# GpSimd scratch writes that space out the indirect scatters of the expert phase

A Trainium2 kernel in raw Bass, reviewed for correctness before it was run.

## The reference

~~~python
import numpy as np
import jax
import jax.numpy as jnp
def _softmax(x, axis=-1):
    return jax.nn.softmax(x, axis=axis)
def _gelu(x):
    return jax.nn.gelu(x, approximate=True)
def _silu(x):
    return jax.nn.silu(x)
def _sigmoid(x):
    return jax.nn.sigmoid(x)
def _layernorm(x, axis=-1, eps=1e-05):
    m = jnp.mean(x, axis=axis, keepdims=True)
    v = jnp.var(x, axis=axis, keepdims=True)
    return (x - m) / jnp.sqrt(v + eps)
def _scatter_add(tgt, idx, src, axis=0):
    return tgt.at[idx].add(src)
def _segment_sum(src, seg, n):
    return jax.ops.segment_sum(src, seg, n)
kernel_name = 'mk_seq_postln_d1_jaxref_r8_f984d6'
def setup_inputs(seed: int=0):
    np.random.seed(seed)
    _w = jnp.asarray
    def _L0_attn_setup():
        import jax, jax.numpy as jnp
        import numpy as np
        B, T, C = (2, 256, 128)
        NH = 16
        HD = C // NH
        def build_alibi_bias(n_head, max_len):
            slopes = jnp.arange(1, n_head + 1, dtype=jnp.float32) / n_head
            ar = jnp.arange(max_len, dtype=jnp.float32)
            return slopes[:, None, None] * (ar[None, None, :] - ar[None, :, None])
        key = jax.random.key(seed)
        ks = jax.random.split(key, 7)
        s = 0.02
        return {'x': jax.random.normal(ks[0], (B, T, C), dtype=jnp.float32), 'q_w': jax.random.normal(ks[1], (C, C), dtype=jnp.float32) * s, 'q_b': jnp.zeros((C,), dtype=jnp.float32), 'kv_w': jax.random.normal(ks[2], (C, 2 * C), dtype=jnp.float32) * s, 'kv_b': jnp.zeros((2 * C,), dtype=jnp.float32), 'o_w': jax.random.normal(ks[3], (C, C), dtype=jnp.float32) * s, 'o_b': jnp.zeros((C,), dtype=jnp.float32)}
    _L0_attn_in = _L0_attn_setup()
    def _L0_ffn_setup():
        import jax, jax.numpy as jnp
        import numpy as np
        TOP_K = 2
        def _ffn(x, gw, uw, dw):
            return jax.nn.silu(x @ gw.T) * (x @ uw.T) @ dw.T
        key = jax.random.key(seed)
        ks = jax.random.split(key, 8)
        w = lambda k, shape: jax.random.normal(k, shape, jnp.float32) * 0.02
        return dict(x=jax.random.normal(ks[0], (4, 256, 128), jnp.float32), gate_w=w(ks[1], (8, 128)), expert_gate=w(ks[2], (8, 352, 128)), expert_up=w(ks[3], (8, 352, 128)), expert_down=w(ks[4], (8, 128, 352)), shared_gate=w(ks[5], (352, 128)), shared_up=w(ks[6], (352, 128)), shared_down=w(ks[7], (128, 352)))
    _L0_ffn_in = _L0_ffn_setup()
    _d = {'L0_attn_x': _L0_attn_in['x'], 'L0_attn_q_w': _L0_attn_in['q_w'], 'L0_attn_q_b': _L0_attn_in['q_b'], 'L0_attn_kv_w': _L0_attn_in['kv_w'], 'L0_attn_kv_b': _L0_attn_in['kv_b'], 'L0_attn_o_w': _L0_attn_in['o_w'], 'L0_attn_o_b': _L0_attn_in['o_b'], 'L0_ffn_gate_w': _L0_ffn_in['gate_w'], 'L0_ffn_expert_gate': _L0_ffn_in['expert_gate'], 'L0_ffn_expert_up': _L0_ffn_in['expert_up'], 'L0_ffn_expert_down': _L0_ffn_in['expert_down'], 'L0_ffn_shared_gate': _L0_ffn_in['shared_gate'], 'L0_ffn_shared_up': _L0_ffn_in['shared_up'], 'L0_ffn_shared_down': _L0_ffn_in['shared_down']}
    _x0 = _d['L0_attn_x']
    _d['L0_attn_x'] = jax.random.normal(jax.random.fold_in(jax.random.key(seed), 1), (16, 512, 128), dtype=_x0.dtype)
    del _x0
    return _d
def reference(L0_attn_x, L0_attn_q_w, L0_attn_q_b, L0_attn_kv_w, L0_attn_kv_b, L0_attn_o_w, L0_attn_o_b, L0_ffn_gate_w, L0_ffn_expert_gate, L0_ffn_expert_up, L0_ffn_expert_down, L0_ffn_shared_gate, L0_ffn_shared_up, L0_ffn_shared_down):
    def _L0_attn_ref(x, q_w, q_b, kv_w, kv_b, o_w, o_b):
        import jax, jax.numpy as jnp
        import numpy as np
        B, T, C = (2, 256, 128)
        NH = 16
        HD = C // NH
        def build_alibi_bias(n_head, max_len):
            slopes = jnp.arange(1, n_head + 1, dtype=jnp.float32) / n_head
            ar = jnp.arange(max_len, dtype=jnp.float32)
            return slopes[:, None, None] * (ar[None, None, :] - ar[None, :, None])
        Bx, Tx, Cx = x.shape
        q = (x @ q_w + q_b).reshape(Bx, Tx, NH, HD).transpose(0, 2, 1, 3)
        kv = (x @ kv_w + kv_b).reshape(Bx, Tx, 2, NH, HD).transpose(2, 0, 3, 1, 4)
        k, v = (kv[0], kv[1])
        att = jnp.einsum('bhqd,bhkd->bhqk', q, k) * (1.0 / np.sqrt(HD))
        att = att + build_alibi_bias(NH, Tx)[None]
        causal = jnp.tril(jnp.ones((Tx, Tx), dtype=bool))
        att = jnp.where(causal[None, None], att, -jnp.inf)
        att = jax.nn.softmax(att, axis=-1)
        y = jnp.einsum('bhqk,bhkd->bhqd', att, v)
        y = y.transpose(0, 2, 1, 3).reshape(Bx, Tx, Cx)
        return y @ o_w + o_b
    def _L0_ffn_ref(x, gate_w, expert_gate, expert_up, expert_down, shared_gate, shared_up, shared_down):
        import jax, jax.numpy as jnp
        import numpy as np
        TOP_K = 2
        def _ffn(x, gw, uw, dw):
            return jax.nn.silu(x @ gw.T) * (x @ uw.T) @ dw.T
        B, S, H = x.shape
        xf = x.reshape(-1, H)
        T = xf.shape[0]
        E = expert_gate.shape[0]
        shared = _ffn(xf, shared_gate, shared_up, shared_down)
        logits = xf @ gate_w.T
        probs = jax.nn.softmax(logits, axis=-1)
        topw, topi = jax.lax.top_k(probs, TOP_K)
        topw = topw / (topw.sum(-1, keepdims=True) + 1e-20)
        comb = jnp.zeros((T, E), xf.dtype).at[jnp.arange(T)[:, None], topi].add(topw)
        def body(acc, ws):
            gw, uw, dw, wcol = ws
            return (acc + _ffn(xf, gw, uw, dw) * wcol[:, None], None)
        routed, _ = jax.lax.scan(body, jnp.zeros_like(xf), (expert_gate, expert_up, expert_down, comb.T))
        return (shared + routed).reshape(B, S, H)
    x = L0_attn_x
    x = _layernorm(x + _L0_attn_ref(x, L0_attn_q_w, L0_attn_q_b, L0_attn_kv_w, L0_attn_kv_b, L0_attn_o_w, L0_attn_o_b), axis=-1)
    x = _layernorm(x + _L0_ffn_ref(x, L0_ffn_gate_w, L0_ffn_expert_gate, L0_ffn_expert_up, L0_ffn_expert_down, L0_ffn_shared_gate, L0_ffn_shared_up, L0_ffn_shared_down), axis=-1)
    return x
_drawn_inputs = setup_inputs
def setup_inputs(seed=0):
    import zlib
    import numpy as np
    out = dict(_drawn_inputs(seed))
    spreads = {'L0_attn_q_b': (0.0, 0.8), 'L0_attn_kv_b': (0.0, 0.351), 'L0_attn_o_b': (0.0, 0.1)}
    factors = {'L0_attn_q_w': 8.0,
     'L0_ffn_gate_w': 8.0,
     'L0_ffn_expert_gate': 8.0,
     'L0_ffn_expert_up': 8.0,
     'L0_ffn_expert_down': 8.0,
     'L0_ffn_shared_gate': 5.908,
     'L0_ffn_shared_up': 5.853,
     'L0_ffn_shared_down': 5.877}
    for name, (base, spread) in spreads.items():
        noise = np.random.default_rng([zlib.crc32(name.encode()), seed]).standard_normal(out[name].shape)
        drawn = base * np.exp(spread * noise) if base else spread * noise
        out[name] = jnp.asarray(drawn.astype(out[name].dtype))
    for name, factor in factors.items():
        out[name] = (out[name] * factor).astype(out[name].dtype)
    return out
~~~

## The kernel before

This version passed the check below.

Parts that the change does not touch are left out, as marked.

~~~python
from contextlib import ExitStack
import concourse.bass as bass
import numpy as np
from concourse import mybir
F32 = mybir.dt.float32
BF16 = mybir.dt.bfloat16
F32R = mybir.dt.float32r
I32 = mybir.dt.int32
U16 = mybir.dt.uint16
ALU = mybir.AluOpType
ACT = mybir.ActivationFunctionType
AX = mybir.AxisListType
P = 128
B, T, C = 16, 512, 128
NH, HD = 16, 8
QT = T // P
NTILE = B * QT
QUAD = 4
NQUAD = NH // QUAD
UNITS = 10
SB, MB = 3, 3
SEQ_UNITS = NQUAD * UNITS
MAXB = 40
PARTS = 3
ROW_TILES, ROWS, SLOTS = 2, 64, 8
Q_PARTS = (0, 1, 2, 0, 1, 0)
K_PARTS = (0, 0, 0, 1, 1, 2)
LOADS = 2 * ROW_TILES * len(Q_PARTS)
PROD = len(Q_PARTS) * HD
BIAS_ROWS = 4
MAX_ROW = PROD + BIAS_ROWS
CUT_ROW = MAX_ROW + PARTS
CUT = 64
STACKS = 3
STACK_ROWS_IN = 16 * 2 * ROW_TILES
VW = 32
SCALE = 1.0 / float(np.sqrt(HD))
NEG = -1.0e38
EPS = 1e-5
# ... lines 40 to 99 left out
KEY_TILES = (0, 1, 3, 2)
NEEDS = (QUAD, 2 * QUAD, 2 * QUAD, UNITS)
# ... lines 102 to 110 left out
MAX_AT = (10, 20, 30, 0)
JOBS = (("xt", "q", "k", "qr", "kr"), ("y0", "y1", "y2", "y3", "v"), ("yn", "o", "ln", "x1t"), ("m", "mr", "lg"))
# ... lines 113 to 127 left out
ROUTE_AT = 9
SCATTER_AT = (10, 13)
READERS = {
# ... lines 131 to 136 left out
STAGE = {"xt": 2, "q": 2, "k": 2, "qr": 2, "kr": 2, "v": 1, "m": 1, "mr": 1, "yn": -1, "o": -1, "ln": -1, "x1t": -1, "lg": -1,
         "rt": 0, "y0": -1, "y1": -1, "y2": -1, "y3": -1}
BANK_ORDER = [j for g in range(NQUAD) for j in plan(g) if j in READERS]
# ... lines 140 to 151 left out
NE = 8
F = 352
FCH = [(j, min(P, F - j)) for j in range(0, F, P)]
NCH = len(FCH)
TURN = 4
CHUNKS = 2
CT = NTILE // CHUNKS
GROUPS = CHUNKS * NE
CSLOT = -(-(2 * CT + NE - 1) // TURN) * TURN
NSLOT = CHUNKS * CSLOT
RW = C + 1
# ... lines 163 to 259 left out
def attention(nc, io, dram, keep):
    with ExitStack() as ctx:
        def sb(name, shape, dt=F32):
            return ctx.enter_context(nc.sbuf_tensor(name, shape, dt))
        def ps(name, cols=T):
            return ctx.enter_context(nc.psum_tensor(name, [P, cols], F32))
        def sem(name):
            return ctx.enter_context(nc.semaphore(name))
# ... lines 268 to 317 left out
        S = {n: sem(n) for n in names}
        x_loaded = [S["x_loaded0"], S["x_loaded1"]]
        CONSTS, CONSTS_READY = 16 * 5, 5
# ... lines 321 to 719 left out
                                          ALU.subtract).then_inc(S["m_rest"], 1)
                    elif name[0] == "y" and name[1] != "n":
                        i = int(name[1])
                        dve.wait_ge(S["y_ps"], st.at(-1, 4, i + 1))
                        if i == 0 and not st.first(-1):
                            dve.wait_ge(S["ynT_ps"], st.at(-2, 1, 1))
                        if i or not st.first(-1):
                            dve.wait_ge(S["y_normed"], st.at(-1, 8, 2 * i))
                        view = misc[:].rearrange("p (h c) -> p h c", c=VW)
                        dve.reciprocal(rsum[:].unsqueeze(2), view[:, :, HD:HD + 1]).then_inc(S["y_normed"], 1)
                        dve.wait_ge(S["y_normed"], st.at(-1, 8, 2 * i + 1))
                        dve.tensor_tensor(ynorm[:, i], view[:, :, 0:HD], rsum[:].unsqueeze(2).to_broadcast([P, NH, HD]),
                                          ALU.mult).then_inc(S["y_normed"], 1)
                    elif name == "o":
                        dve.wait_ge(S["o_ps"], st.at(-1, 1, 1))
                        dve.wait_ge(S["res_biased"], st.at(-1, 1, 1))
                        if not st.first(-1):
                            dve.wait_ge(S["ln_done"], st.at(-2, 12, 12))
                            dve.wait_ge(S["x1T_ps"], st.at(-2, 1, 1))
                            dve.wait_ge(S["x1_kept"], st.at(-2, 1, 1))
                        dve.tensor_tensor(x1_tiles[:].rearrange("p i c -> p (i c)"), misc[:],
                                          xres[:].rearrange("p i c -> p (i c)"), ALU.add).then_inc(S["z_ready"], 1)
                        dve.wait_ge(S["z_ready"], st.at(-1, 1, 1))
                        for i in range(QT):
                            dve.bn_stats(stats[:, i, :], x1_tiles[:, i, :]).then_inc(S["ln_done"], 1)
                        dve.wait_ge(S["ln_done"], st.at(-1, 12, 4))
                        dve.sem_inc(S["stats_passed"], 1)
                        for i in range(QT):
                            dve.bn_aggr(mean_var[:, i, :], stats[:, i, :]).then_inc(S["ln_done"], 1)
                    elif name == "ln":
                        dve.wait_ge(S["rstd_ready"], st.at(-1, 2, 2))
                        for i in range(QT):
                            dve.tensor_scalar(x1_tiles[:, i, :], x1_tiles[:, i, :], mean_var[:, i, 0:1], rstd[:, i:i + 1],
                                              ALU.subtract, ALU.mult).then_inc(S["ln_done"], 1)
                    elif name == "rt":
                        for _ in range(8):
                            next(route, None)
                    elif name == "lg":
                        dve.wait_ge(S["lg_ps"], st.at(-1, 1, 1))
                        dve.tensor_copy(keep["logits"][:, bass.ds((st.number - 1) * QT, QT), :],
                                        misc[:, 0:QT * 8].rearrange("p (i e) -> p i e", e=8)).then_inc(S["logits_kept"], 1)
                route = routing(dve, S, keep, 0, misc)
                def route_some(st, n):
                    if st.number == ROUTE_AT:
                        if n == 0:
                            dve.wait_ge(S["logits_kept"], CT // QT)
                            dve.wait_ge(S["late_loaded"], 96)
                            dve.wait_ge(S["routing_set"], 2)
                        if n < 12 or n >= 30:
                            next(route, None)
                def take_max(st, n):
                    dve.wait_ge(S["max_ready"], st.at(max_stage(n), MAXB, n + 1))
                    tile, slot = place_of(max_blocks(n)[0][0])
                    h = tile * SLOTS + slot
                    if n % 10 < 2 * QUAD:
                        out = (maxA if n % 10 < QUAD else maxB)[:, h, :].unsqueeze(1)
                    else:
                        out = maxC[:, h:h + 2, :]
                    dve.tensor_reduce(out.rearrange("p a b -> p (a b)"), maxed[st.at(max_stage(n), MAXB, n) % MB][:].rearrange("p (j t) -> p j t", t=P),
                                      AX.X, ALU.max).then_inc(S["max_taken"], 1)
                    if n < MAXB - 1:
                        return
                    dve.wait_ge(S["max_taken"], st.at(1, MAXB, MAXB))
                    if not st.first(1):
                        dve.wait_ge(S["m_ps"], st.at(0, 1, 1))
                    for i, src in ((3, maxA[:]), (2, maxB[:, :, 0:3]), (1, maxC[:])):
                        dve.tensor_reduce(rowmax[:, :, i:i + 1].rearrange("p h i -> p (h i)"), src, AX.X,
                                          ALU.max).then_inc(S["rowmax_ready"], 1)
                    dve.tensor_copy(rowmax[:, :, 0:1], maxB[:, :, 3:4]).then_inc(S["rowmax_ready"], 1)
                def body(st):
                    at = [0]
                    for g in range(NQUAD):
                        for item in plan(g):
                            if item.startswith("max") and st.has(max_stage(int(item[3:]))):
                                if item == "max0" and not st.first(2):
                                    dve.wait_ge(S["rowmax_ready"], st.at(1, 4, 4))
                                take_max(st, int(item[3:]))
                                at[0] += 1
                                route_some(st, at[0] - 1)
                            elif item in STAGE and has_job(st.number, item):
                                job(st, item)
                steps(dve, body)
def routing_constants():
    before = bf16_bits(np.triu(np.ones((P, P), np.float32), 1))
    rank = np.arange(NE, 0, -1, dtype=np.float32)
    slot_row = np.repeat(np.arange(NSLOT, dtype=np.float32) % CSLOT * P, NE - 1).reshape(NSLOT, NE - 1)
    token = np.arange(NTILE, dtype=np.float32)[None, :] % CT * P + np.arange(P, dtype=np.float32)[:, None]
    ids = np.stack([2 * token + 1, 2 * token + 2], axis=1)
    return before, rank, slot_row, ids
SHARED, ROUTED = "shared", "routed"
LOAD, TURNED, HIDDEN, DOWN = 5, 2, -2, -3
NORM_LAG = 3
HELD = 6
PARTED = NCH * CT // QT
KINDS = [SHARED] * PARTED + [ROUTED] * NSLOT + [SHARED] * PARTED
WHICH = [*range(PARTED), *range(NSLOT), *range(PARTED, 2 * PARTED)]
STEPS = range(-LOAD, len(KINDS) - DOWN + NORM_LAG + 14)
MIX = ((PARTED + CSLOT + 4, 2), (PARTED + NSLOT + 5, 1))
SPLIT_AT = 8
PACE = 7
def tile_at(at):
    return (KINDS[at], WHICH[at]) if 0 <= at < len(KINDS) else (None, None)
def part_at(at, parts):
    kind, n = tile_at(at)
    if kind != SHARED:
        return None, None
    group, part = divmod(n, NCH)
    return (group, part) if part in parts else (None, None)
def mixed_at(step, lag):
    for chunk, (first, every) in enumerate(MIX):
        turn, rest = divmod(step - first, every)
        if rest == 0 and 0 <= turn - lag < CT:
            return chunk * CT + turn - lag
    return None
def experts(nc, io, dram, keep):
    with ExitStack() as ctx:
        def sb(name, shape, dt=F32):
            return ctx.enter_context(nc.sbuf_tensor("e_" + name, shape, dt))
        def ps(name):
            return ctx.enter_context(nc.psum_tensor("e_" + name, [P, T], F32))
        def sem(name):
            return ctx.enter_context(nc.semaphore("e_" + name))
        x1, logits, top, place_i = keep["x1"], keep["logits"], keep["top"], keep["place_i"]
        ident = sb("ident", [P, P])
        slot_row = sb("slot_row", [1, NSLOT, NE - 1])
        raw = sb("raw", [P, NE, 2, F])
        w_in = sb("w_in", [P, NE + 1, 2, 2, F], F32R)
        w_down = sb("w_down", [P, NE, NCH, C])
        shared_in, shared_down = keep["shared_in"], keep["shared_down"]
        expo = sb("expo", [P, NTILE, NE])
        ratio = sb("ratio", [P, NTILE])
        norm = sb("norm", [P, NTILE])
        prob = [sb("prob_best", [P, NTILE]), sb("prob_second", [P, NTILE])]
        weight = [sb("weight_best", [P, NTILE]), sb("weight_second", [P, NTILE])]
        past = sb("past", [1, NSLOT, NE - 1])
        expert_f = sb("expert_f", [1, NSLOT])
        expert_i = sb("expert_i", [1, NSLOT], I32)
        xs = sb("xs", [P, TURN, RW])
        row_i = sb("row_i", [P, NSLOT], I32)
        prefix = sb("prefix", [P, T])
        xT = [sb(f"xT{n}", [P, 2, P], F32R) for n in range(3)]
        gate = [sb(f"gate{n}", [P, T]) for n in range(2)]
        hid = [sb(f"hid{n}", [P, T]) for n in range(3)]
        group_in = [sb(f"group_in{n}", [P, T]) for n in range(2)]
        group_x = [sb(f"group_x{n}", [P, 2, T], F32R) for n in range(2)]
        hT = [sb(f"hT{n}", [P, NCH * P]) for n in range(2)]
        after_raw = raw[:].rearrange("p e w f -> p (e w f)")[:, 0:5 * TURN * C].rearrange("p (n c) -> p n c", c=C)
        ys = after_raw[:, 0:TURN]
        picked = after_raw[:, TURN:3 * TURN].rearrange("p (s n) c -> p s n c", n=2)
        mixed = after_raw[:, 3 * TURN:4 * TURN]
        result = after_raw[:, 4 * TURN:5 * TURN]
        stats = sb("stats", [P, TURN, 6])
        mean_var = sb("mean_var", [P, TURN, 2])
        var_eps = sb("var_eps", [P, TURN])
        minus_half = sb("minus_half", [P, 1])
        rstd = sb("rstd", [P, TURN])
        gate_ps = [ps(f"gate_ps{n}") for n in range(2)]
        up_ps = [ps(f"up_ps{n}") for n in range(2)]
        x_ps = [ps(f"x_ps{n}") for n in range(2)]
        h_ps, y_ps = ps("h_ps"), ps("y_ps")
        group_ps = [h_ps, y_ps]
        names = """const_loaded experts_loaded const_set weight_kept weight_rest routed chosen prefix_ps prefix_kept placed places
            exponents exponents_done weighted experts_set ids_set x_scattered row_ready x_ready xT_kept xT_rest gate_ready up_ready
            silu_done hid_done h_ready hT_kept y_ready y_taken half_set mix_half mixed stats_taken aggregated stats_ready
            rstd_ready result_ready group_kept group_rest group_ready group_taken""".split()
        S = {n: sem(n) for n in names}
        group_loaded = [sem(f"group_loaded{n}") for n in range(2)]
        xs_loaded = [sem(f"xs_loaded{n}") for n in range(TURN)]
        y_stored = [[sem(f"y{c}_stored{n}") for n in range(TURN)] for c in range(CHUNKS)]
        picked_in = [sem(f"picked_in{n}") for n in range(TURN)]
        out_stored = [sem(f"out_stored{n}") for n in range(TURN)]
        CONSTS, EXPERTS_IN = 16 * 2, 16 * 4
        STORED = 16 * (CSLOT // TURN)
        def split_at(step):
            return divmod(step - SPLIT_AT, 2) if 0 <= step - SPLIT_AT < 2 * NE else None
        with nc.Block() as block:
            @block.vector
            def _(dve):
                for n in range(3):
                    dve.memset(hid[n][:, F:], 0.0).then_inc(S["const_set"], 1)
                def keep_rest(e, w):
                    dve.wait_ge(S["weight_kept"], 2 * ((e + 1) % (NE + 1)) + w + 1)
                    whole = shared_in[:, w, :] if e == NE else raw[:, e, w, :]
                    dve.tensor_tensor(w_in[:, e, w, 1, :], whole, w_in[:, e, w, 0, :].bitcast(F32),
                                      ALU.subtract).then_inc(S["weight_rest"], 1)
                for w in range(2):
                    keep_rest(NE, w)
                route = routing(dve, S, keep, 1, prefix)
                while next(route) != "top":
                    pass
                dve.wait_ge(S["routed"], 7)
                by_expert = [P, NTILE, NE]
                dve.tensor_tensor(expo[:], logits[:], top[0][:].unsqueeze(2).to_broadcast(by_expert),
                                  ALU.subtract).then_inc(S["exponents"], 1)
                dve.tensor_tensor(ratio[:], top[1][:], top[0][:], ALU.subtract).then_inc(S["exponents"], 1)
                def weigh():
                    dve.wait_ge(S["exponents_done"], 2)
                    dve.tensor_reduce(norm[:], expo[:], AX.X, ALU.add).then_inc(S["weighted"], 1)
                    yield
                    dve.wait_ge(S["weighted"], 1)
                    dve.reciprocal(prob[0][:], norm[:]).then_inc(S["weighted"], 1)
                    yield
                    dve.wait_ge(S["weighted"], 2)
                    dve.tensor_tensor(prob[1][:], ratio[:], prob[0][:], ALU.mult).then_inc(S["weighted"], 1)
                    yield
                    dve.wait_ge(S["weighted"], 3)
                    dve.tensor_tensor(norm[:], prob[0][:], prob[1][:], ALU.add).then_inc(S["weighted"], 1)
                    yield
                    dve.wait_ge(S["weighted"], 4)
                    dve.tensor_scalar(norm[:], norm[:], 1e-20, None, ALU.add).then_inc(S["weighted"], 1)
                    yield
                    dve.wait_ge(S["weighted"], 5)
                    dve.reciprocal(norm[:], norm[:]).then_inc(S["weighted"], 1)
                    yield
                    dve.wait_ge(S["weighted"], 6)
                    for n in range(2):
                        dve.tensor_tensor(weight[n][:], prob[n][:], norm[:], ALU.mult).then_inc(S["weighted"], 1)
                    yield
                def choose_experts():
                    dve.wait_ge(S["const_loaded"], CONSTS)
                    for c in range(CHUNKS):
                        s = slice(c * CSLOT, (c + 1) * CSLOT)
                        dve.tensor_tensor(past[:, s, :], slot_row[:, s, :],
                                          keep["ends"][0:1, c, 0:NE - 1].unsqueeze(1).to_broadcast([1, CSLOT, NE - 1]),
                                          ALU.is_ge).then_inc(S["experts_set"], 1)
                        yield
                    dve.wait_ge(S["experts_set"], 2)
                    dve.tensor_reduce(expert_f[:], past[:], AX.X, ALU.add).then_inc(S["experts_set"], 1)
                    yield
                    dve.wait_ge(S["experts_set"], 3)
                    dve.tensor_copy(expert_i[:], expert_f[:]).then_inc(S["experts_set"], 1)
                    yield
                weighing, choosing = weigh(), choose_experts()
                for step in STEPS:
                    kind, n = tile_at(step)
                    if kind:
                        dve.wait_ge(S["silu_done"], step + 1)
                        dve.wait_ge(S["up_ready"], step + 1)
                        kind_before, n_before = tile_at(step - len(hid))
                        if kind_before == ROUTED:
                            dve.wait_ge(S["h_ready"], n_before + 1)
                        elif kind_before == SHARED:
                            dve.wait_ge(S["group_ready"], n_before + 1)
                        rows, cols = (slice(0, FCH[n % NCH][1]), T) if kind == SHARED else (slice(0, P), F)
                        dve.tensor_tensor(hid[step % len(hid)][rows, 0:cols], gate[step % 2][rows, 0:cols],
                                          up_ps[step % 2][rows, 0:cols], ALU.mult).then_inc(S["hid_done"], 1)
                    kind, n = tile_at(step + TURNED)
                    if kind == ROUTED:
                        x = xT[n % len(xT)]
                        dve.wait_ge(S["xT_kept"], n + 1)
                        dve.tensor_tensor(x[:, 1, :], x_ps[n % 2][:, 0:P], x[:, 0, :].bitcast(F32),
                                          ALU.subtract).then_inc(S["xT_rest"], 1)
                        dve.tensor_scalar(row_i[:, n:n + 1], xs[:, n % TURN, C:RW], -1.0, None,
                                          ALU.add).then_inc(S["row_ready"], 1)
                    group, part = part_at(step + DOWN, (NCH - 1,))
                    if group is not None:
# ... lines 976 to 1119 left out
                            pe.wait_ge(S["hT_kept"], NSLOT)
                        elif n == PARTED + NCH:
                            pe.wait_ge(S["y_taken"], NSLOT)
                        if part == 0 and group >= 2:
                            pe.wait_ge(S["group_taken"], group - 1)
                        f0, fw = FCH[part]
                        for i in range(QT):
                            last = pe.matmul(group_ps[group % 2][:, i * P:(i + 1) * P], hid[at % len(hid)][0:fw, i * P:(i + 1) * P],
                                             shared_down[0:fw, part, :], start=part == 0 and i == 0, stop=part == NCH - 1,
                                             skip_group_check=True)
                        last.then_inc(S["group_ready"], 1)
                    elif kind == ROUTED:
                        if n == 0:
                            pe.wait_ge(S["group_taken"], CT // QT - 1)
                        else:
                            pe.wait_ge(S["hT_kept"], n)
                        for j in range(NCH):
                            last = pe.transpose(h_ps[:, j * P:(j + 1) * P], hid[at % len(hid)][:, j * P:(j + 1) * P], ident[:])
                        last.then_inc(S["h_ready"], 1)
                    at = step + DOWN
                    kind, n = tile_at(at)
                    if kind == ROUTED:
                        e = expert(at)
                        if n == 0:
                            pe.wait_ge(S["group_taken"], CT // QT)
                        else:
                            pe.wait_ge(S["y_taken"], n)
                        pe.wait_ge(S["hT_kept"], n + 1)
                        for j, (f0, fw) in enumerate(FCH):
                            last = pe.matmul(y_ps[:, 0:C], hT[n % 2][0:fw, j * P:(j + 1) * P],
                                             w_down[0:fw, e, j, :].rearrange("p a c -> p (a c)"),
                                             start=j == 0, stop=j == NCH - 1)
                        last.then_inc(S["y_ready"], 1)
            @block.scalar
            def _(act):
                def keep_high(e, w):
                    whole = shared_in[:, w, :] if e == NE else raw[:, e, w, :]
                    act.activation(w_in[:, e, w, 0, :], whole, ACT.Copy).then_inc(S["weight_kept"], 1)
                for w in range(2):
                    keep_high(NE, w)
                for step in STEPS:
                    if step == 0:
                        act.wait_ge(group_loaded[1], 16)
                        for e in range(0, NE, NE // 2):
                            act.dma_start(raw[:, e:e + NE // 2, :, :], io["w_in"][:, e:e + NE // 2, :, :]).then_inc(S["experts_loaded"], 16)
                        for e in range(0, NE, NE // 2):
                            act.dma_start(w_down[:, e:e + NE // 2, :, :], io["w_down"][:, e:e + NE // 2, :, :]).then_inc(S["experts_loaded"], 16)
                    elif step == 5:
                        act.wait_ge(S["exponents"], 2)
                        for t in (expo[:].rearrange("p t e -> p (t e)"), ratio[:]):
                            act.activation(t, t, ACT.Exp).then_inc(S["exponents_done"], 1)
                    kind, n = tile_at(step)
                    if kind:
                        act.wait_ge(S["gate_ready"], step + 1)
                        if step >= 2:
                            act.wait_ge(S["hid_done"], step - 1)
                        rows, cols = (slice(0, FCH[n % NCH][1]), T) if kind == SHARED else (slice(0, P), F)
                        act.activation(gate[step % 2][rows, 0:cols], gate_ps[step % 2][rows, 0:cols], ACT.Silu).then_inc(S["silu_done"], 1)
                    kind, n = tile_at(step + TURNED)
                    if kind == ROUTED:
                        act.wait_ge(S["x_ready"], n + 1)
                        act.activation(xT[n % len(xT)][:, 0, :], x_ps[n % 2][:, 0:P], ACT.Copy).then_inc(S["xT_kept"], 1)
                    group, part = part_at(step + TURNED, (0,))
                    if group is not None:
                        act.wait_ge(group_loaded[group % 2], 16 * (group // 2 + 1))
                        act.activation(group_x[group % 2][:, 0, :], group_in[group % 2][:], ACT.Copy).then_inc(S["group_kept"], 1)
                    kind, n = tile_at(step + HIDDEN)
                    if kind == ROUTED:
                        act.wait_ge(S["h_ready"], n + 1)
                        act.activation(hT[n % 2][:], h_ps[:, 0:NCH * P], ACT.Copy).then_inc(S["hT_kept"], 1)
                    if split_at(step):
                        act.wait_ge(S["experts_loaded"], EXPERTS_IN)
                        keep_high(*split_at(step))
                    kind, n = tile_at(step + DOWN)
                    if kind == ROUTED:
                        chunk, tile = divmod(n, CSLOT)
                        slot = n % TURN
                        act.wait_ge(S["y_ready"], n + 1)
                        if tile >= TURN:
                            act.wait_ge(y_stored[chunk][slot], 16 * (tile // TURN))
                        elif chunk:
                            act.wait_ge(y_stored[0][slot], STORED)
                        act.activation(ys[:, slot, :], y_ps[:, 0:C], ACT.Copy).then_inc(S["y_taken"], 1)
            @block.gpsimd
            def _(pool):
                pool.memset(minus_half[:], -0.5).then_inc(S["half_set"], 1)
                pool.wait_ge(S["half_set"], 1)
                scattered = [0]
                def scatter_next():
                    choice, t = divmod(scattered[0], CT)
                    if choice == 2:
                        return
                    if t == 0:
                        if choice == 0:
                            pool.wait_ge(S["places"], 1)
                        else:
                            pool.wait_ge(S["x_scattered"], 16 * CT)
                        pool.tensor_copy(x1[:, CT:NTILE, C:RW], keep["ids"][:, choice, CT:NTILE].unsqueeze(2)).then_inc(S["ids_set"], 1)
                        pool.wait_ge(S["ids_set"], choice + 1)
                    scatter(pool, keep, dram, 1, t, choice, S["x_scattered"])
                    scattered[0] += 1
                for step in STEPS:
                    group, part = part_at(step + TURNED, (0,))
                    if group is not None:
                        pool.wait_ge(S["group_kept"], group + 1)
                        pool.tensor_tensor(group_x[group % 2][:, 1, :], group_in[group % 2][:],
                                           group_x[group % 2][:, 0, :].bitcast(F32), ALU.subtract).then_inc(S["group_rest"], 1)
                    if 10 <= step < PARTED:
                        pool.wait_ge(S["gate_ready"], step + 1)
                        scatter_next()
                        if step % 4 == 3:
                            scatter_next()
                    kind, n = tile_at(step + DOWN)
                    if kind == ROUTED:
                        chunk, slot = n // CSLOT, n % TURN
                        pool.wait_ge(S["y_taken"], n + 1)
                        pool.wait_ge(S["row_ready"], n + 1)
                        pool.indirect_dma_start(out=dram["y_tokens"][chunk],
                                                out_offset=bass.IndirectOffsetOnAxis(ap=row_i[:, n:n + 1], axis=0),
                                                in_=ys[:, slot, :], in_offset=None, bounds_check=2 * CT * P - 1,
                                                oob_is_err=False).then_inc(y_stored[chunk][slot], 16)
                        if chunk == 0 and (n + 1) * PACE // 10 > n * PACE // 10:
                            scatter_next()
                    tile = mixed_at(step, 2)
                    if tile is not None:
                        slot = tile % TURN
                        pool.wait_ge(S["stats_ready"], tile + 1)
                        pool.tensor_tensor(rstd[:, slot:slot + 1], var_eps[:, slot:slot + 1], minus_half[:],
                                           ALU.pow).then_inc(S["rstd_ready"], 1)
                        if tile >= TURN:
                            pool.wait_ge(out_stored[slot], 16 * (tile // TURN))
                        pool.wait_ge(S["rstd_ready"], tile + 1)
                        pool.tensor_scalar(result[:, slot, :], mixed[:, slot, :], mean_var[:, slot, 0:1],
                                           rstd[:, slot:slot + 1], ALU.subtract, ALU.mult).then_inc(S["result_ready"], 1)
_INPUTS = {"x": "L0_attn_x", "q_w": "L0_attn_q_w", "q_b": "L0_attn_q_b", "kv_w": "L0_attn_kv_w", "kv_b": "L0_attn_kv_b",
           "o_w": "L0_attn_o_w", "o_b": "L0_attn_o_b", "gate_w": "L0_ffn_gate_w", "expert_gate": "L0_ffn_expert_gate",
           "expert_up": "L0_ffn_expert_up", "expert_down": "L0_ffn_expert_down", "shared_gate": "L0_ffn_shared_gate",
           "shared_up": "L0_ffn_shared_up", "shared_down": "L0_ffn_shared_down"}
def constants():
    q, k = stack_constants()
    before, rank, slot_row, ids = routing_constants()
    eye = np.eye(P, dtype=np.float32)
    halves, causal = causal_constants()
    return {"ident": eye, "halves": halves, "causal": causal, "qstack_rows": q,
            "kstack_rows": k, "before": before, "rank": rank, "slot_row": slot_row, "ids": ids}
def laid_out(a):
    kv = [(a["kv_w"][:, 0:C], a["kv_w"][:, C:]), (a["kv_b"][0:C], a["kv_b"][C:])]
    kv_w, kv_b = (np.concatenate([by_place(k), v], axis=-1) for k, v in kv)
    into = [np.concatenate([a["expert_" + n], a["shared_" + n][None]]).transpose(2, 0, 1) for n in ("gate", "up")]
    down = np.zeros((NE + 1, C, NCH * P), np.float32)
    down[:, :, 0:F] = np.concatenate([a["expert_down"], a["shared_down"][None]])
    down = down.reshape(NE + 1, C, NCH, P).transpose(3, 0, 2, 1)
    a = {n: v for n, v in a.items() if not n.startswith(("expert_", "shared_"))}
    a |= {"w_in": np.ascontiguousarray(np.stack(into, axis=2)), "w_down": np.ascontiguousarray(down)}
    return a | {"q_w": by_place(a["q_w"]), "q_b": by_place(a["q_b"]), "kv_w": kv_w, "kv_b": kv_b}
def build(nc, io):
    dram = {"out": io["out"],
            "x_sorted": [nc.dram_tensor(f"x_sorted{c}", (CSLOT * P, RW), F32).ap() for c in range(CHUNKS)],
            "x1T": nc.dram_tensor("x1T_all", (B, P, T), F32).ap(),
            "y_tokens": [nc.dram_tensor(f"y_tokens{c}", (2 * CT * P, C), F32).ap() for c in range(CHUNKS)]}
    with ExitStack() as ctx:
        def sb(name, shape, dt=F32):
            return ctx.enter_context(nc.sbuf_tensor(name, shape, dt))
        keep = {"x1": sb("x1_all", [P, NTILE, RW]), "logits": sb("logits", [P, NTILE, NE]), "rank": sb("rank", [P, NE]),
                "ids": sb("ids", [P, 2, NTILE]), "before": sb("before", [P, P], BF16), "onesb": sb("onesb", [P, P], BF16),
                "top": [sb("best", [P, NTILE]), sb("second", [P, NTILE])], "keyed": sb("keyed", [P, CT, NE]),
                "top_key": sb("top_key", [P, CT]), "one": [sb(f"one{n}", [P, CT, NE]) for n in range(2)],
                "others": sb("others", [P, CT, NE]), "chosen": sb("chosen", [P, CT, NE], BF16),
                "counts": sb("counts", [P, NE, CT]), "running": sb("running", [P, NE, CT]),
                "ones_f": sb("ones_f", [P, NE * CT]), "first": sb("first", [P, NE]), "group_n": sb("group_n", [P, NE]),
                "group_i": sb("group_i", [P, NE], I32), "padded": sb("padded", [P, NE]), "shift": sb("place_shift", [P, NE]),
                "ends": sb("ends", [P, CHUNKS, NE]), "place": sb("place", [P, CT, NE]), "place_f": sb("place_f", [P, CT]),
                "place_i": [sb("place_best", [P, NTILE], I32), sb("place_second", [P, NTILE], I32)]}
        keep |= {"shared_in": sb("shared_in", [P, 2, F]), "shared_down": sb("shared_down", [P, NCH, C])}
        attention(nc, io, dram, keep)
        experts(nc, io, dram, keep)
def kernel(**inputs):
    import concourse.bacc as bacc
    from concourse.bass_utils import run_bass_kernel_spmd
    nc = bacc.Bacc("TRN2", target_bir_lowering=False, num_devices=1)
    arrays = laid_out({n: np.ascontiguousarray(inputs[source]) for n, source in _INPUTS.items()}) | constants()
    io = {n: nc.dram_tensor("in_" + n, a.shape, mybir.dt.from_np(a.dtype), kind="ExternalInput").ap()
          for n, a in arrays.items()}
    io["out"] = nc.dram_tensor("out", (B * T, C), F32, kind="ExternalOutput").ap()
    build(nc, io)
    said = run_bass_kernel_spmd(nc, [{"in_" + n: a for n, a in arrays.items()}], core_ids=[0])
    return np.asarray(said.results[0]["out"]).reshape(B, T, C)
~~~

## The change

The change spaces out the indirect DMAs that the GpSimd queue issues in the expert phase. A small scratch tile, `pause`, of 256 fp32 columns is allocated. GpSimd fills it with zeros before each token scatter of the second chunk and before each store of a routed result. Nobody reads the tile, so the data flow and every semaphore count stay as they were, and only the issue times of the DMAs move.

~~~diff
--- before.py
+++ after.py
@@ -815,8 +815,9 @@
 WHICH = [*range(PARTED), *range(NSLOT), *range(PARTED, 2 * PARTED)]
 STEPS = range(-LOAD, len(KINDS) - DOWN + NORM_LAG + 14)
 MIX = ((PARTED + CSLOT + 4, 2), (PARTED + NSLOT + 5, 1))
 SPLIT_AT = 8
+PAUSE = 256
 PACE = 7
 def tile_at(at):
     return (KINDS[at], WHICH[at]) if 0 <= at < len(KINDS) else (None, None)
 def part_at(at, parts):
@@ -872,8 +873,9 @@
         mean_var = sb("mean_var", [P, TURN, 2])
         var_eps = sb("var_eps", [P, TURN])
         minus_half = sb("minus_half", [P, 1])
         rstd = sb("rstd", [P, TURN])
+        pause = sb("pause", [P, PAUSE])
         gate_ps = [ps(f"gate_ps{n}") for n in range(2)]
         up_ps = [ps(f"up_ps{n}") for n in range(2)]
         x_ps = [ps(f"x_ps{n}") for n in range(2)]
         h_ps, y_ps = ps("h_ps"), ps("y_ps")
@@ -1215,8 +1217,9 @@
                         else:
                             pool.wait_ge(S["x_scattered"], 16 * CT)
                         pool.tensor_copy(x1[:, CT:NTILE, C:RW], keep["ids"][:, choice, CT:NTILE].unsqueeze(2)).then_inc(S["ids_set"], 1)
                         pool.wait_ge(S["ids_set"], choice + 1)
+                    pool.memset(pause[:], 0.0)
                     scatter(pool, keep, dram, 1, t, choice, S["x_scattered"])
                     scattered[0] += 1
                 for step in STEPS:
                     group, part = part_at(step + TURNED, (0,))
@@ -1231,8 +1234,9 @@
                             scatter_next()
                     kind, n = tile_at(step + DOWN)
                     if kind == ROUTED:
                         chunk, slot = n // CSLOT, n % TURN
+                        pool.memset(pause[:], 0.0)
                         pool.wait_ge(S["y_taken"], n + 1)
                         pool.wait_ge(S["row_ready"], n + 1)
                         pool.indirect_dma_start(out=dram["y_tokens"][chunk],
                                                 out_offset=bass.IndirectOffsetOnAxis(ap=row_i[:, n:n + 1], axis=0),
~~~

## The check

The check is the build for the chip, then a run in the instruction-level simulator with its race detector on. The run must end, and the outputs must be finite and agree with the reference within bounds. The ways it can end:

A. it passes
B. a data race: two accesses to the same memory (SBUF, PSUM or DRAM) that nothing orders, a PSUM bank conflict among them
C. a semaphore race: a wait that different increments can meet, or an increment or clear that is not ordered with a wait and can change what the wait sees
D. deadlock or hang: instructions wait on each other for ever, whether the build finds the cycle, the simulator stops, or the run times out
E. NaN or inf turns up in an output or on the way
F. wrong values: finite, but they differ from the reference by more than the check allows
G. a read of memory that was never written or still holds another tile's data, or an access out of bounds
H. the build refuses the kernel: no space, an operand or instruction that the hardware rules do not allow, or a check of the builder such as low-precision accumulation
I. the chip stops the program with an error

## The review, before the run

**Space.** `pause` is `[P, 256]` fp32, which is 1 KiB per partition.
- The `keep` tensors take about 50.7 KB per partition.
- The experts' tensors take about 132.3 KB before the change. The largest are `w_in` at 50,688 B, `raw` at 22,528 B and `w_down` at 12,288 B.
- The new total is about 184 KB, below the roughly 208 KiB that the Trainium skill's SBUF page leaves usable on trn2.
- `pause` is the last SBUF tensor allocated in `experts`, so no other address moves. PSUM is untouched.

**Overlay on attention's memory.** `pause` may lie on bytes that an attention tensor used. The first memset comes at step 10, after the attention `nc.Block()` has closed and many waits have passed. This is a small risk.

**Legality.** A GpSimd memset of an fp32 SBUF tile over 128 partitions is ordinary. `pool.memset(minus_half[:], -0.5)` already does the same.

**Semaphore counts and deadlock.** The new instructions neither wait nor increment. `x_scattered`, `y_stored`, `ids_set`, `row_ready` and `y_taken` keep their counts. In the routed branch the memset stands before `pool.wait_ge(S["y_taken"], n + 1)` and depends on nothing, so no cycle can form.

**Values.** Nothing reads `pause`. Outputs and finiteness cannot change through data. Later DMA issue is covered by existing waits such as `y_stored` and `x_scattered`.

**Ordering of `pause` with itself.** This is the place that deserves the least trust.
- Every call of `pool.memset(pause[:], 0.0)` writes the same 128 x 256 elements, and none has a `.then_inc`. No later wait can therefore name its completion.
- The first window is `10 <= step < PARTED` with `PARTED = 3 * 32 / 4 = 24`. It makes one scatter per step and two at steps 11, 15, 19 and 23, so 18 scatters.
- At step 11 the two `scatter_next()` calls follow each other, and the visible sequence is memset, scatter, memset. No visible wait stands between the writes. The body of `scatter` is not shown, but it could not wait on a memset that signals nothing.
- Between steps 10 and 11 stands `pool.wait_ge(S["gate_ready"], step + 1)`, a TensorE count that no memset of `pause` feeds.
- The routed branch adds 144 more writes. The following `y_taken` and `row_ready` waits come from ScalarE and VectorE. With `PACE = 7`, many slots of chunk 0 also call `scatter_next()` straight after the store's DMA.

So some successive writes, those at step 11 among them, are ordered only by GpSimd's program order. On silicon the overlap looks harmless: each Q7 core writes its own 16 partitions, and every write is zero. The question is whether the detector accepts program order on one engine.

The surrounding code suggests that it does not. Before each `dve.reciprocal(rsum[:]...)` VectorE waits on its own `y_normed` count at `2 * i`, which protects only the reuse of `rsum` on that engine. Before `max0` it waits on its own `rowmax_ready`, only so that `maxA` is not overwritten under its own reads. GpSimd's rewrite of the `x1` id column is fenced by `ids_set` and `x_scattered`. The reuse of `rstd` appears to be fenced through `stats_ready`. No same-engine overwrite in the visible code goes without a semaphore path.

The later `group_rest` and `ids_set` increments could order some pairs if in-order completion is credited. They cannot cover the pair at step 11. An increment on each memset and a wait on the previous count would close the gap, as would a separate column range for each use.

**What would make it pass.** If the detector treats two writes by one in-order engine as ordered, nothing else here is at fault.

Chances: A 0.36, B 0.57, C 0.01, D 0.01, E 0.005, F 0.01, G 0.01, H 0.02, I 0.005.

Forecast: B.

## The result

The version failed with a data race.

~~~text
RaceCondition: Single-core race (core 0)
WRITE(e_pause) without proper synchronization with prior op WRITE(e_pause) which is Pool instruction #820, but this WRITE is only synchronized with Pool instructions through #819.
Prior Instruction I-29647 :  PL Memset wait:S[e_ids_set]>=1 out=[dt.float32@e_pause_set:[[256, 128], [1, 256]]] mode=Const constant=0 
Current Instruction I-29652 :  PL Memset wait:S[e_gate_ready]>=12 out=[dt.float32@e_pause_set:[[256, 128], [1, 256]]] mode=Const constant=0 
~~~

## The repair

A later version passed the same check. Against the failing version:

~~~diff
--- before.py
+++ after.py
@@ -877,19 +877,19 @@
         pause = sb("pause", [P, PAUSE])
         gate_ps = [ps(f"gate_ps{n}") for n in range(2)]
         up_ps = [ps(f"up_ps{n}") for n in range(2)]
         x_ps = [ps(f"x_ps{n}") for n in range(2)]
         h_ps, y_ps = ps("h_ps"), ps("y_ps")
         group_ps = [h_ps, y_ps]
         names = """const_loaded experts_loaded const_set weight_kept weight_rest routed chosen prefix_ps prefix_kept placed places
             exponents exponents_done weighted experts_set ids_set x_scattered row_ready x_ready xT_kept xT_rest gate_ready up_ready
             silu_done hid_done h_ready hT_kept y_ready y_taken half_set mix_half mixed stats_taken aggregated stats_ready
-            rstd_ready result_ready group_kept group_rest group_ready group_taken""".split()
+            rstd_ready result_ready paused group_kept group_rest group_ready group_taken""".split()
         S = {n: sem(n) for n in names}
         group_loaded = [sem(f"group_loaded{n}") for n in range(2)]
         xs_loaded = [sem(f"xs_loaded{n}") for n in range(TURN)]
         y_stored = [[sem(f"y{c}_stored{n}") for n in range(TURN)] for c in range(CHUNKS)]
         picked_in = [sem(f"picked_in{n}") for n in range(TURN)]
         out_stored = [sem(f"out_stored{n}") for n in range(TURN)]
         CONSTS, EXPERTS_IN = 16 * 2, 16 * 4
         STORED = 16 * (CSLOT // TURN)
         def split_at(step):
@@ -1200,48 +1200,53 @@
                         if tile >= TURN:
                             act.wait_ge(y_stored[chunk][slot], 16 * (tile // TURN))
                         elif chunk:
                             act.wait_ge(y_stored[0][slot], STORED)
                         act.activation(ys[:, slot, :], y_ps[:, 0:C], ACT.Copy).then_inc(S["y_taken"], 1)
             @block.gpsimd
             def _(pool):
                 pool.memset(minus_half[:], -0.5).then_inc(S["half_set"], 1)
                 pool.wait_ge(S["half_set"], 1)
-                scattered = [0]
+                scattered, pauses = [0], [0]
+                def take_pause():
+                    if pauses[0]:
+                        pool.wait_ge(S["paused"], pauses[0])
+                    pool.memset(pause[:], 0.0).then_inc(S["paused"], 1)
+                    pauses[0] += 1
                 def scatter_next():
                     choice, t = divmod(scattered[0], CT)
                     if choice == 2:
                         return
                     if t == 0:
                         if choice == 0:
                             pool.wait_ge(S["places"], 1)
                         else:
                             pool.wait_ge(S["x_scattered"], 16 * CT)
                         pool.tensor_copy(x1[:, CT:NTILE, C:RW], keep["ids"][:, choice, CT:NTILE].unsqueeze(2)).then_inc(S["ids_set"], 1)
                         pool.wait_ge(S["ids_set"], choice + 1)
-                    pool.memset(pause[:], 0.0)
+                    take_pause()
                     scatter(pool, keep, dram, 1, t, choice, S["x_scattered"])
                     scattered[0] += 1
                 for step in STEPS:
                     group, part = part_at(step + TURNED, (0,))
                     if group is not None:
                         pool.wait_ge(S["group_kept"], group + 1)
                         pool.tensor_tensor(group_x[group % 2][:, 1, :], group_in[group % 2][:],
                                            group_x[group % 2][:, 0, :].bitcast(F32), ALU.subtract).then_inc(S["group_rest"], 1)
                     if 10 <= step < PARTED:
                         pool.wait_ge(S["gate_ready"], step + 1)
                         scatter_next()
                         if step % 4 == 3:
                             scatter_next()
                     kind, n = tile_at(step + DOWN)
                     if kind == ROUTED:
                         chunk, slot = n // CSLOT, n % TURN
-                        pool.memset(pause[:], 0.0)
+                        take_pause()
                         pool.wait_ge(S["y_taken"], n + 1)
                         pool.wait_ge(S["row_ready"], n + 1)
                         pool.indirect_dma_start(out=dram["y_tokens"][chunk],
                                                 out_offset=bass.IndirectOffsetOnAxis(ap=row_i[:, n:n + 1], axis=0),
                                                 in_=ys[:, slot, :], in_offset=None, bounds_check=2 * CT * P - 1,
                                                 oob_is_err=False).then_inc(y_stored[chunk][slot], 16)
                         if chunk == 0 and (n + 1) * PACE // 10 > n * PACE // 10:
                             scatter_next()
                     tile = mixed_at(step, 2)
~~~

## Which parts matter

Each of these was run through the same check:

- only the part of the repair at lines 886 to 886 (from `rstd_ready result_ready group_kept group_rest group_ready group_taken"`) of the failing version: failed with a data race, as before
- only the part of the repair at lines 1209 to 1209 (from `scattered = [0]`) of the failing version: failed with a data race, as before
- the repair without its part at lines 1221 to 1221 (from `pool.memset(pause[:], 0.0)`) of the failing version: failed with a data race, as before
- the repair without its part at lines 1238 to 1238 (from `pool.memset(pause[:], 0.0)`) of the failing version: failed with a data race, as before

## Why

**The fault.** Both new lines read `pool.memset(pause[:], 0.0)`. Every call writes the same tile, 128 partitions by 256 columns. Neither call has a `.then_inc`, so none of these writes has an increment of its own that a wait could name. From the second call on, each one overwrites bytes whose earlier write gave no signal of its own, and between some of these pairs no printed wait depends on that write in any other way.

**How the message arises.** The waits printed in the message locate the pair.
- The prior memset carries `wait:S[e_ids_set]>=1`. That wait stands before a `pause` memset only when `choice` is 0 and `t` is 0. This is the first `scatter_next()`, at step 10.
- Step 10 makes only one such call, because 10 % 4 is 2. It issues no routed store either, because step + `DOWN` is 7, which is below `PARTED` = 24.
- The current memset carries `wait:S[e_gate_ready]>=12`. The line is `pool.wait_ge(S["gate_ready"], step + 1)`, so this is the first call at step 11.
- At step 11 GpSimd issues no `group_x` subtraction, because `part_at(13, (0,))` gives part 1 and is skipped.

So the printed code between the two writes offers only the scatter, whose body is not shown, and the `gate_ready` wait, and the first memset feeds no count.

The tool calls the first memset Pool instruction #820 and credits the second with Pool instructions through #819. In the code, the `tensor_copy` of the ids comes just before the first memset, signals `ids_set`, and is waited for. It is probably #819, but the message does not name it. In any case the proven order ends one instruction before the write that is overwritten. Program order on the GpSimd queue counts for nothing here.

**The repair.** `take_pause()` puts `.then_inc(S["paused"], 1)` on every memset. Before every memset but the first it waits for `pauses[0]`, the number already issued. Only these memsets raise `paused`, so a count of k means that the first k have finished.

There are 208 memsets in all: 64 scatters (two choices times `CT` = 32) and `NSLOT` = 144 routed stores. The chain therefore has 207 waits. Each wait is met by memsets issued earlier on the same queue, so it adds no cycle.

This orders the writes in fact and does not merely hide them from the detector. Since every write is zero and nothing reads the tile, it changes no value.

**Which lines matter.**
- The semaphore's name alone still fails. So does the part that holds the counter and the definition of `take_pause`, because neither alters a memset.
- Leaving either call site as a bare memset also fails, so both calls are needed.
- The calls in turn need the definition and the name. The repair without just the name, or without just the definition, was not run.
- The change from `scattered = [0]` to `scattered, pauses = [0], [0]` leaves `scattered` as it was.
- The constant `PAUSE`, the allocation of `pause`, and the scatters and stores themselves are not at fault.

**Not settled.** The messages of the partial runs are not printed, so the pair that fails when only line 1238 is left bare is unknown. The runs also do not show whether the pauses achieve the spacing they were added for.

## On a chip

No harm on a chip is shown, and it looks as if only the checker objects. The Trainium skill's page "GPSIMD Engine Reference" says that consecutive Pool instructions are no barrier between the Q7 cores, but also that each core serves its own 16 partitions and takes the next instruction after finishing its share. By the code both writes put zeros on the same partitions and nothing reads the tile; nothing was run on a chip.

## The review in hindsight

The review chose the right letter for the right cause. The deciding step was to note that "none has a `.then_inc`. No later wait can therefore name its completion", and then to read the neighbouring code's own same-engine waits on `y_normed` and `rowmax_ready` as a sign that program order is not accepted.

It stressed the two back-to-back calls inside step 11. The reported pair is one earlier, step 10 against step 11. The review covered that pair too, with its remark that `gate_ready` is a count "that no memset of `pause` feeds".

One suggested cure does not hold up. "A separate column range for each use" would need 208 ranges. At 256 fp32 columns that is 208 KiB per partition, on top of the review's own total of about 184 KB, so it cannot fit unless the memsets are made much shorter.

The sentence "No same-engine overwrite in the visible code goes without a semaphore path" is also broader than the cases listed for it.

## What to carry to other kernels

When a change adds an instruction only for its timing, treat its output as a real buffer. If it is written more than once, check that a wait or an explicit drain proves the earlier write finished, such as a wait on that write's own increment, even on one engine (matmuls of one row tile on TensorE, which complete in program order, apart), and even if the tile is never read. Check every call site: here each site left as a bare memset was enough to fail the check. A wait that happens to stand in between helps only if its count depends on the earlier write having finished.
